# Building each panel's t on the Vector engine: half-sum and 32×32 block transposes replace the PE turn and the Scalar-engine strip copies, with t's buffers moved

A Trainium2 kernel in raw Bass, reviewed for correctness before it was run.

## The reference

~~~python
import numpy as np
import jax
import jax.numpy as jnp
def _softmax(x, axis=-1):
    return jax.nn.softmax(x, axis=axis)
def _gelu(x):
    return jax.nn.gelu(x, approximate=True)
def _silu(x):
    return jax.nn.silu(x)
def _sigmoid(x):
    return jax.nn.sigmoid(x)
def _layernorm(x, axis=-1, eps=1e-05):
    m = jnp.mean(x, axis=axis, keepdims=True)
    v = jnp.var(x, axis=axis, keepdims=True)
    return (x - m) / jnp.sqrt(v + eps)
def _scatter_add(tgt, idx, src, axis=0):
    return tgt.at[idx].add(src)
def _segment_sum(src, seg, n):
    return jax.ops.segment_sum(src, seg, n)
kernel_name = 'mk_adj_preln_d1_adj_r2_351932'
def setup_inputs(seed: int=0):
    np.random.seed(seed)
    _w = jnp.asarray
    def _rec_inputs():
        import jax
        import jax.numpy as jnp
        _gk = jax.random.key(seed)
        x = 0.0001732 + 1 * jax.random.normal(jax.random.fold_in(_gk, 1), (5120, 64), jnp.float32)
        _w = (1.0 + jnp.arange(5120, dtype=jnp.float32)) ** (-0.5)
        _w = _w / _w.mean()
        _pij = jnp.clip(0.00078125 * _w[:, None] * _w[None, :], 0.0, 1.0)
        _a = jax.random.uniform(jax.random.fold_in(_gk, 2), (5120, 5120)) < _pij
        _af = _a.astype(jnp.float32)
        _af = _af * jax.random.uniform(jax.random.fold_in(_gk, 3), (5120, 5120), jnp.float32, 0.05, 0.02)
        adj = _af
        return (x, adj)
    x, adj = _rec_inputs()
    def _L0_gnn_setup():
        import jax, jax.numpy as jnp
        import numpy as np
        N_USERS = 2048
        N_ITEMS = 3072
        EMB = 64
        LN_EPS = 1e-05
        key = jax.random.key(seed)
        ks = jax.random.split(key, 10)
        N = N_USERS + N_ITEMS
        ego = jax.random.normal(ks[0], (N, EMB), jnp.float32)
        adj = (jax.random.uniform(ks[1], (N, N), jnp.float32) < 0.01).astype(jnp.float32) * 0.02
        xav = float(np.sqrt(6.0 / (EMB + EMB)))
        W_u = jax.random.uniform(ks[2], (EMB, EMB), jnp.float32, -xav, xav)
        W_i = jax.random.uniform(ks[3], (EMB, EMB), jnp.float32, -xav, xav)
        diag_u = jax.random.uniform(ks[4], (N_USERS,), jnp.float32, 0.99, 1.01)
        diag_i = jax.random.uniform(ks[5], (N_ITEMS,), jnp.float32, 0.99, 1.01)
        par_u = jax.random.uniform(ks[6], (2,), jnp.float32, 0.0, 0.99)
        par_i = jax.random.uniform(ks[7], (2,), jnp.float32, 0.0, 0.99)
        ln_gamma = jnp.ones((EMB,), jnp.float32)
        ln_beta = jnp.zeros((EMB,), jnp.float32)
        return {'ego_embeddings': ego, 'adj': adj, 'W_u': W_u, 'diag_u': diag_u, 'par_u': par_u, 'W_i': W_i, 'diag_i': diag_i, 'par_i': par_i, 'ln_gamma': ln_gamma, 'ln_beta': ln_beta}
    _L0_gnn_all = _L0_gnn_setup()
    _L0_gnn_in = {k: v for k, v in _L0_gnn_all.items() if k in ('W_u', 'diag_u', 'par_u', 'W_i', 'diag_i', 'par_i', 'ln_gamma', 'ln_beta')}
    del _L0_gnn_all
    return {'x': x, 'adj': adj, 'L0_gnn_W_u': _L0_gnn_in['W_u'], 'L0_gnn_diag_u': _L0_gnn_in['diag_u'], 'L0_gnn_par_u': _L0_gnn_in['par_u'], 'L0_gnn_W_i': _L0_gnn_in['W_i'], 'L0_gnn_diag_i': _L0_gnn_in['diag_i'], 'L0_gnn_par_i': _L0_gnn_in['par_i'], 'L0_gnn_ln_gamma': _L0_gnn_in['ln_gamma'], 'L0_gnn_ln_beta': _L0_gnn_in['ln_beta']}
def reference(x, adj, L0_gnn_W_u, L0_gnn_diag_u, L0_gnn_par_u, L0_gnn_W_i, L0_gnn_diag_i, L0_gnn_par_i, L0_gnn_ln_gamma, L0_gnn_ln_beta):
    import jax
    import jax.numpy as jnp
    def _L0_gnn_ref(ego_embeddings, adj, W_u, diag_u, par_u, W_i, diag_i, par_i, ln_gamma, ln_beta):
        import jax, jax.numpy as jnp
        import numpy as np
        N_USERS = 2048
        N_ITEMS = 3072
        EMB = 64
        LN_EPS = 1e-05
        nu = diag_u.shape[0]
        res = ego_embeddings
        ego_u = ego_embeddings[:nu]
        ego_i = ego_embeddings[nu:]
        u = par_u[0] * par_u[1] * (diag_u[:, None] * ego_u @ W_u) + ego_u
        i = par_i[0] * par_i[1] * (diag_i[:, None] * ego_i @ W_i) + ego_i
        e = jnp.concatenate([u, i], axis=0)
        h = adj @ (adj.T @ e)
        mu = jnp.mean(h, axis=-1, keepdims=True)
        var = jnp.var(h, axis=-1, keepdims=True)
        out = (h - mu) * jax.lax.rsqrt(var + LN_EPS) * ln_gamma + ln_beta + res
        return out
    h = jnp.maximum(_layernorm(x, axis=-1), 0.0)
    x = x + _L0_gnn_ref(h, adj, L0_gnn_W_u, L0_gnn_diag_u, L0_gnn_par_u, L0_gnn_W_i, L0_gnn_diag_i, L0_gnn_par_i, L0_gnn_ln_gamma, L0_gnn_ln_beta)
    return x
_drawn_inputs = setup_inputs
def setup_inputs(seed=0):
    import zlib
    import numpy as np
    out = dict(_drawn_inputs(seed))
    spreads = {'L0_gnn_ln_gamma': (1.0, 0.2), 'L0_gnn_ln_beta': (0.0, 0.1)}
    factors = {'L0_gnn_diag_u': 8.0, 'L0_gnn_W_i': 2.924, 'L0_gnn_diag_i': 8.0}
    for name, (base, spread) in spreads.items():
        noise = np.random.default_rng([zlib.crc32(name.encode()), seed]).standard_normal(out[name].shape)
        drawn = base * np.exp(spread * noise) if base else spread * noise
        out[name] = jnp.asarray(drawn.astype(out[name].dtype))
    for name, factor in factors.items():
        out[name] = (out[name] * factor).astype(out[name].dtype)
    return out
~~~

## The kernel before

This version passed the check below.

~~~python
from contextlib import ExitStack
import concourse.bass as bass
from concourse import mybir
P = 128
N = 5120
D = 64
N_USERS = 2048
Q = 32
QUADRANTS = P // Q
ROWS = 1024
GROUPS = N // ROWS
GT = ROWS // P
HALF = GT // 2
WIDE = 256
PANELS = N // WIDE
LAST = PANELS - 1
BLOCKS = WIDE // P
STRIPS = WIDE // Q
TURNED = GROUPS - 1
LOADED = GROUPS - 1
TILES = N // P
USER_GROUPS = N_USERS // ROWS
BANK = 512
GAMMA = TILES + 4
SMALL = GAMMA + 2 * D + 2 * P
WARM = 4
LN_EPS = 1e-5
F32 = mybir.dt.float32
ALU = mybir.AluOpType
ACT = mybir.ActivationFunctionType
AX = mybir.AxisListType
def gnn_layer(nc, x, small, adj_rows, adj_cols, out):
    ctx = ExitStack()
    with ctx:
        def sb(name, shape):
            return ctx.enter_context(nc.sbuf_tensor(name, shape, F32))
        def ps(name, shape):
            return ctx.enter_context(nc.psum_tensor(name, shape, F32))
        def sem(name):
            return ctx.enter_context(nc.semaphore(name))
        natural = sb("natural", [P, 2, GROUPS, GT, WIDE])
        strips = sb("strips", [P, 2, STRIPS, TURNED, GT, Q])
        cols = sb("cols", [P, 2, 2, BLOCKS, BANK])
        xs = sb("xs", [P, TILES, D])
        e = sb("e", [P, TILES, D])
        ident = sb("ident", [P, P])
        centre = sb("centre", [P, 2, P])
        smalls = sb("smalls", [P, SMALL])
        diag_s = smalls[:, 0:TILES]
        par = smalls[:, TILES:TILES + 4].rearrange("p (n v) -> p n v", n=2)
        gamma_s = smalls[:, GAMMA:GAMMA + D]
        beta_s = smalls[:, GAMMA + D:GAMMA + 2 * D]
        wdiag = smalls[:, GAMMA + 2 * D:SMALL].rearrange("p (n c) -> p n c", n=2)
        eps = sb("eps", [P, 1])
        idle = sb("idle", [P, 1])
        centred = sb("centred", [P, 2, GT, D])
        squares = sb("squares", [P, 2, GT, D])
        scaled = sb("scaled", [P, 2, GT, D])
        h_in = sb("h_in", [P, 2, GT, D])
        total = sb("total", [P, 2, GT])
        var = sb("var", [P, 2, GT])
        rstd = sb("rstd", [P, 2, GT])
        rstd_diag = sb("rstd_diag", [P, 2, GT])
        across = sb("across", [P, 2, BANK])
        h_across = natural[:, 0, 0].rearrange("p t c -> p (t c)").rearrange("p (m k q i) -> p m k q i", m=TURNED,
                                                                            k=HALF, q=QUADRANTS)
        t_across = sb("t_across", [P, WIDE])
        t = sb("t", [P, 3, BLOCKS, D])
        t_strips = centred
        cols_last = natural[:, 0, 1].rearrange("p t c -> p (t c)").rearrange("p (s b c) -> p s b c", s=2, b=BLOCKS)
        h_acc = ps("h_acc", [P, GROUPS, BANK])
        t_acc = ps("t_acc", [P, 2, BANK])
        t_turned = ps("t_turned", [P, BANK])
        s_x = [sem(f"s_x{m}") for m in range(GROUPS)]
        s_small = sem("s_small")
        s_natural = [[sem(f"s_natural{a}{m}") for m in range(GROUPS)] for a in range(2)]
        s_cols = [sem(f"s_cols{a}") for a in range(2)]
        s_cols_last = sem("s_cols_last")
        s_eps = sem("s_eps")
        s_idle = sem("s_idle")
        s_zero = sem("s_zero")
        s_ident = sem("s_ident")
        s_centre_part = sem("s_centre_part")
        s_centre = sem("s_centre")
        s_scale = sem("s_scale")
        s_total = sem("s_total")
        s_centred = sem("s_centred")
        s_squares = sem("s_squares")
        s_var = sem("s_var")
        s_std = sem("s_std")
        s_rstd = sem("s_rstd")
        s_rstd_diag = sem("s_rstd_diag")
        s_dh = sem("s_dh")
        s_h = sem("s_h")
        s_dh_across = sem("s_dh_across")
        s_dh_copied = sem("s_dh_copied")
        s_dhw = sem("s_dhw")
        s_e = sem("s_e")
        s_res_part = sem("s_res_part")
        s_res = sem("s_res")
        s_first = sem("s_first")
        s_strips = sem("s_strips")
        s_t_across = sem("s_t_across")
        s_t_turned = sem("s_t_turned")
        s_t = sem("s_t")
        s_t_strips = sem("s_t_strips")
        s_loaded_done = sem("s_loaded_done")
        s_strips_done = sem("s_strips_done")
        s_strips_last = sem("s_strips_last")
        s_o_low = sem("s_o_low")
        s_o_high = sem("s_o_high")
        s_o_loaded = sem("s_o_loaded")
        s_o_centred = sem("s_o_centred")
        s_o_scaled = sem("s_o_scaled")
        s_o_added = sem("s_o_added")
        s_o_done = sem("s_o_done")
        s_out = sem("s_out")
        def middle_steps(eng, step):
            with eng.Fori(1, PANELS // 2 - 1) as i:
                step(2 * i, 0, i)
                step(2 * i + 1, 1, i)
            step(LAST - 1, 0, LAST // 2)
        def firsts(g, m):
            return GROUPS * g + m + 1
        def firsts_0(g, m):
            if g == 0:
                return (1, 3, 5, 7, 9)[m]
            return (2, 4, 6, 8, 10)[m]
        def out_banks(m):
            pair = (t_acc[:, 0:2], h_acc[:, 0:2], h_acc[:, 2:4], t_acc[:, 0:2], h_acc[:, 0:2])[m]
            return pair.rearrange("p n (k f c) -> p (n k) f c", k=2, f=2)
        def strips_across(half, q):
            return (h_across[:, 2 * half:2 * half + 2, :, q:q + 2].rearrange("p m k q i -> p q (m k) i"),
                    h_acc[:, q:q + 2, 2 * P * half:2 * P * (half + 1)].rearrange("p q (k i) -> p q k i", i=Q))
        def residual(m):
            return xs[:, rows_of(m), :].rearrange("p (s k) d -> p k s d", s=2)
        def rows_of(m):
            return slice(GT * m, GT * (m + 1))
        def by_tile(v, d=D):
            return v.unsqueeze(2).to_broadcast([P, GT, d])
        block = ctx.enter_context(nc.Block())
        @block.sync
        def _(sp):
            sp.dma_start(xs[:, 0:GT, :], x[:, 0:GT, :]).then_inc(s_x[0], 16)
            sp.dma_start(smalls[:], small).then_inc(s_small, 16)
            def load_natural(g, m):
                sp.dma_start(natural[:, g % 2, m].rearrange("p t c -> p (t c)"),
                             adj_rows[g, m]).then_inc(s_natural[g % 2][m], 16)
            def load_cols(g):
                sp.dma_start(cols[:, g % 2].rearrange("p s b c -> p (s b c)"),
                             adj_cols[g]).then_inc(s_cols[g % 2], 16)
            for m in range(GROUPS):
                for g in range(2):
                    load_natural(g, m)
            for g in range(2):
                load_cols(g)
            for g in range(2, PANELS):
                for m in range(GROUPS):
                    sp.wait_ge(s_first, firsts_0(g - 2, m) if g < 4 else firsts(g - 2, m))
                    if m < TURNED:
                        sp.wait_ge(s_strips, TURNED * (g - 2) + m + 1)
                    load_natural(g, m)
                if g < LAST:
                    sp.wait_ge(s_loaded_done, g - 1)
                    load_cols(g)
            sp.wait_ge(s_first, firsts(LAST - 1, 1))
            sp.wait_ge(s_strips, TURNED * (LAST - 1) + 2)
            sp.dma_start(cols_last.rearrange("p s b c -> p (s b c)"), adj_cols[LAST]).then_inc(s_cols_last, 16)
            for m in range(GROUPS):
                if m < LOADED:
                    sp.wait_ge(s_o_added, m + 1)
                else:
                    sp.wait_ge(s_o_done, 1)
                sp.dma_start(out[:, rows_of(m), :], xs[:, rows_of(m), :]).then_inc(s_out, 16)
            sp.wait_ge(s_out, 16 * GROUPS)
        @block.gpsimd
        def _(pool):
            nc.gpsimd.memset(eps[:], LN_EPS).then_inc(s_eps, 1)
            nc.gpsimd.memset(across[:], 0.0).then_inc(s_idle, 1)
            nc.gpsimd.memset(ident[:], 0.0).then_inc(s_zero, 1)
            pool.wait_ge(s_zero, 1)
            nc.gpsimd.affine_select(out=ident[:], in_=ident[:], compare_op=ALU.not_equal, fill=1.0, base=0,
                                    pattern=[[-1, P]], channel_multiplier=1).then_inc(s_ident, 1)
            nc.gpsimd.memset(centre[:, 0], 0.0).then_inc(s_zero, 1)
            for m in range(GROUPS):
                pool.wait_ge(s_h, m + 1)
                nc.gpsimd.tensor_tensor(xs[:, rows_of(m), :], xs[:, rows_of(m), :], h_in[:, m % 2],
                                        ALU.add).then_inc(s_res_part, 1)
            pool.wait_ge(s_small, 16)
            for m in range(GROUPS):
                pool.wait_ge(s_res_part, m + 1)
                nc.gpsimd.tensor_tensor(xs[:, rows_of(m), :], xs[:, rows_of(m), :],
                                        beta_s.unsqueeze(1).to_broadcast([P, GT, D]),
                                        ALU.add).then_inc(s_res, 1)
            pool.wait_ge(s_zero, 2)
            pool.wait_ge(s_res, GROUPS)
            for d in range(2):
                half = slice(D * d, D * (d + 1))
                nc.gpsimd.memset(centre[half, 0, half], -1.0 / D).then_inc(s_centre_part, 1)
            pool.wait_ge(s_centre_part, 2)
            nc.gpsimd.affine_select(out=centre[:, 0], in_=centre[:, 0], compare_op=ALU.not_equal, fill=1.0 - 1.0 / D,
                                    base=0, pattern=[[-1, P]], channel_multiplier=1).then_inc(s_centre, 1)
            pool.wait_ge(s_centre, 1)
            nc.gpsimd.tensor_tensor(centre[:, 1].rearrange("p (s d) -> p s d", s=2),
                                    centre[:, 0].rearrange("p (s d) -> p s d", s=2),
                                    gamma_s.unsqueeze(1).to_broadcast([P, 2, D]), ALU.mult).then_inc(s_centre, 1)
            for m in range(LOADED):
                pool.wait_ge(s_o_scaled, m + 1)
                nc.gpsimd.tensor_tensor(residual(m), scaled[:, m % 2].rearrange("p (k s) d -> p k s d", s=2),
                                        residual(m), ALU.add).then_inc(s_o_added, 1)
        @block.scalar
        def _(act):
            for m in range(1, GROUPS):
                act.dma_start(xs[:, rows_of(m), :], x[:, rows_of(m), :]).then_inc(s_x[m], 16)
            act.wait_ge(s_eps, 1)
            nc.scalar.activation(idle[:], eps[:], ACT.Sqrt)
            def square(n):
                act.wait_ge(s_centred, n + 1)
                if n >= 2:
                    act.wait_ge(s_var, n - 1)
                nc.scalar.activation(squares[:, n % 2], centred[:, n % 2], ACT.Square).then_inc(s_squares, 1)
            def std(n):
                act.wait_ge(s_var, n + 1)
                nc.scalar.activation(var[:, n % 2], var[:, n % 2], ACT.Sqrt, bias=eps[:],
                                     scale=1.0 / D).then_inc(s_std, 1)
            def layer_input(m, tiles):
                if tiles[0] == 0:
                    act.wait_ge(s_rstd, m + 1)
                    if m >= 2:
                        act.wait_ge(s_e, m - 1)
                        act.wait_ge(s_res_part, m - 1)
                for k in tiles:
                    last = nc.scalar.activation(h_in[:, m % 2, k], centred[:, m % 2, k], ACT.Relu,
                                                scale=rstd[:, m % 2, k:k + 1])
                if tiles[-1] == GT - 1:
                    last.then_inc(s_h, 1)
            def dh_across(m):
                act.wait_ge(s_dh_across, m + 1)
                if m >= 2:
                    act.wait_ge(s_dhw, m - 1)
                nc.scalar.copy(across[:, m % 2], h_acc[:, m]).then_inc(s_dh_copied, 1)
            def keep_t_across(g, a, done):
                act.wait_ge(s_first, done)
                if not (isinstance(g, int) and g == 0):
                    act.wait_ge(s_t_turned, g)
                nc.scalar.copy(t_across[:], t_acc[:, a, 0:WIDE]).then_inc(s_t_across, 1)
            def spread_t(g, a):
                act.wait_ge(s_t, g + 1)
                into_t = t[:, 2 if isinstance(g, int) and g == LAST else a]
                for c in range(QUADRANTS):
                    for q in range(QUADRANTS):
                        into = t_strips[Q * q:Q * (q + 1), a].rearrange("p (b c) d -> p b c d", c=QUADRANTS)
                        last = nc.scalar.copy(into[:, :, c], into_t[Q * c:Q * (c + 1)])
                last.then_inc(s_t_strips, 1)
            def step(g, a, half):
                keep_t_across(g, a, firsts(g, GROUPS - 1))
                spread_t(g, a)
            square(0)
            std(0)
            square(1)
            layer_input(0, range(6))
            dh_across(0)
            layer_input(0, range(6, GT))
            for m in range(1, GROUPS):
                std(m)
                if m + 1 < GROUPS:
                    square(m + 1)
                dh_across(m)
                layer_input(m, range(GT))
            for g in range(2):
                keep_t_across(g, g, firsts_0(g, GROUPS - 1))
            for g in range(2):
                spread_t(g, g)
            middle_steps(act, step)
            step(LAST, 1, LAST // 2)
            def square_out(m):
                n = GROUPS + m
                act.wait_ge(s_o_centred, m + 1)
                act.wait_ge(s_var, n - 1)
                nc.scalar.activation(squares[:, n % 2].rearrange("p (k s) d -> p k (s d)", s=2), out_banks(m)[:, :, 0],
                                     ACT.Square).then_inc(s_squares, 1)
                std(n)
            act.wait_ge(s_strips_last, 1)
            for half in range(2):
                nc.scalar.copy(*strips_across(half, 0)).then_inc(s_o_low, 1)
            for m in range(GROUPS):
                if m == LOADED:
                    act.wait_ge(s_loaded_done, PANELS)
                    nc.scalar.copy(across[:, 0], h_acc[:, LOADED]).then_inc(s_o_loaded, 1)
                square_out(m)
        @block.vector
        def _(dve):
            def row_sums(m):
                dve.wait_ge(s_x[m], 16)
                nc.vector.tensor_reduce(total[:, m % 2], xs[:, rows_of(m), :], AX.X, ALU.add).then_inc(s_total, 1)
            def centre_rows(m):
                dve.wait_ge(s_total, m + 1)
                if m >= 2:
                    dve.wait_ge(s_h, m - 1)
                nc.vector.scalar_tensor_tensor(centred[:, m % 2], by_tile(total[:, m % 2]), -1.0 / D,
                                               xs[:, rows_of(m), :], ALU.mult, ALU.add).then_inc(s_centred, 1)
            def sum_squares(n):
                dve.wait_ge(s_squares, n + 1)
                nc.vector.tensor_reduce(var[:, n % 2], squares[:, n % 2], AX.X, ALU.add).then_inc(s_var, 1)
            def inverse_deviation(n):
                dve.wait_ge(s_std, n + 1)
                nc.vector.reciprocal(rstd[:, n % 2], var[:, n % 2]).then_inc(s_rstd, 1)
                dve.wait_ge(s_rstd, n + 1)
                return by_tile(rstd[:, n % 2])
            def scaled_input(m):
                inverse_deviation(m)
                if m == 0:
                    dve.wait_ge(s_scale, 2)
                nc.vector.tensor_tensor(rstd_diag[:, m % 2], rstd[:, m % 2], diag_s[:, rows_of(m)],
                                        ALU.mult).then_inc(s_rstd_diag, 1)
                dve.wait_ge(s_rstd_diag, m + 1)
                if m >= 2:
                    dve.wait_ge(s_dh_across, m - 1)
                nc.vector.scalar_tensor_tensor(scaled[:, m % 2], centred[:, m % 2], 0.0, by_tile(rstd_diag[:, m % 2]),
                                               ALU.max, ALU.mult).then_inc(s_dh, 1)
            def embed(m):
                dve.wait_ge(s_dhw, m + 1)
                dve.wait_ge(s_h, m + 1)
                nc.vector.tensor_tensor(e[:, rows_of(m), :], h_acc[:, m].rearrange("p (k d) -> p k d", d=D),
                                        h_in[:, m % 2], ALU.add).then_inc(s_e, 1)
            def turn_strips(g, a, half, m):
                dve.wait_ge(s_natural[a][m], 16 * (half + 1))
                if not (isinstance(g, int) and g < 2):
                    dve.wait_ge(s_strips_done, g - 1)
                nc.vector.transpose(strips[:, a, :, m].rearrange("p c t i -> p t c i"),
                                    natural[:, a, m].rearrange("p t (c j) -> p t c j", j=Q)).then_inc(s_strips, 1)
            def keep_t(g, a, into):
                dve.wait_ge(s_t_turned, g + 1)
                nc.vector.tensor_reduce(t[:, into], t_turned[:, 0:2 * WIDE // 2].rearrange("p (b s d) -> p b d s",
                                                                                       b=BLOCKS, s=2),
                                        AX.X, ALU.add).then_inc(s_t, 1)
            def step(g, a, half):
                for m in range(TURNED):
                    turn_strips(g, a, half, m)
                keep_t(g, a, 2 if isinstance(g, int) and g == LAST else a)
            row_sums(0)
            centre_rows(0)
            dve.wait_ge(s_small, 16)
            for n, (lo, hi) in enumerate(((0, N_USERS // P), (N_USERS // P, TILES))):
                nc.vector.tensor_scalar(diag_s[:, lo:hi], diag_s[:, lo:hi], par[:, n, 0:1], par[:, n, 1:2],
                                        ALU.mult, ALU.mult).then_inc(s_scale, 1)
            row_sums(1)
            sum_squares(0)
            centre_rows(1)
            scaled_input(0)
            for m in range(GROUPS):
                if m + 2 < GROUPS:
                    row_sums(m + 2)
                if m + 1 < GROUPS:
                    sum_squares(m + 1)
                if m + 2 < GROUPS:
                    centre_rows(m + 2)
                embed(m)
                if m + 1 < GROUPS:
                    scaled_input(m + 1)
                if m >= 1:
                    turn_strips(0, 0, 0, m - 1)
            for g in range(2):
                keep_t(g, g, g)
            for m in range(TURNED):
                turn_strips(1, 1, 0, m)
            middle_steps(dve, step)
            step(LAST, LAST % 2, LAST // 2)
            dve.wait_ge(s_strips_last, 1)
            for half in range(2):
                nc.vector.tensor_copy(*strips_across(half, 2)).then_inc(s_o_high, 1)
            for m in range(GROUPS):
                sum_squares(GROUPS + m)
                r = inverse_deviation(GROUPS + m).rearrange("p (k s) d -> p k s d", s=2)
                if m >= 2:
                    dve.wait_ge(s_o_added, m - 1)
                nc.vector.tensor_tensor(scaled[:, m % 2].rearrange("p (k s) d -> p k s d", s=2),
                                        out_banks(m)[:, :, 1].rearrange("p k (s d) -> p k s d", s=2), r,
                                        ALU.mult).then_inc(s_o_scaled, 1)
            dve.wait_ge(s_o_scaled, GROUPS)
            dve.wait_ge(s_res, GROUPS)
            nc.vector.tensor_tensor(residual(LOADED), scaled[:, LOADED % 2].rearrange("p (k s) d -> p k s d", s=2),
                                    residual(LOADED), ALU.add).then_inc(s_o_done, 1)
        @block.tensor
        def _(pe):
            def dh_turn(m):
                if m == 0:
                    pe.wait_ge(s_ident, 1)
                pe.wait_ge(s_dh, m + 1)
                for b in range(HALF):
                    last = nc.tensor.transpose(h_acc[:, m, P * b:P * (b + 1)],
                                               scaled[:, m % 2, 2 * b:2 * b + 2, :].rearrange("p k d -> p (k d)"),
                                               ident[:])
                last.then_inc(s_dh_across, 1)
            def dh_weights(m):
                if m == 0:
                    pe.wait_ge(s_small, 16)
                pe.wait_ge(s_dh_copied, m + 1)
                for b in range(HALF):
                    last = nc.tensor.matmul(h_acc[:, m, P * b:P * (b + 1)], across[:, m % 2, P * b:P * (b + 1)],
                                            wdiag[:, int(m >= USER_GROUPS)], start=True, stop=True)
                last.then_inc(s_dhw, 1)
            def first(g, a, half, m, ks=range(HALF)):
                if ks[0] == 0:
                    pe.wait_ge(s_natural[a][m], 16 * (half + 1))
                for k in ks:
                    for s in range(2):
                        last = nc.tensor.matmul(t_acc[D * s:D * (s + 1), a, 0:WIDE], e[:, GT * m + HALF * s + k, :],
                                                natural[:, a, m, HALF * s + k],
                                                start=(m == 0 and k == 0),
                                                stop=(m == GROUPS - 1 and k == HALF - 1))
                if ks[-1] == HALF - 1:
                    last.then_inc(s_first, 1)
            def t_turn(g):
                pe.wait_ge(s_t_across, g + 1)
                if not (isinstance(g, int) and g == 0):
                    pe.wait_ge(s_t, g)
                for b in range(BLOCKS):
                    last = nc.tensor.transpose(t_turned[:, P * b:P * (b + 1)], t_across[:, P * b:P * (b + 1)],
                                               ident[:])
                last.then_inc(s_t_turned, 1)
            def second_loaded(g, a, half):
                if isinstance(g, int) and g == LAST:
                    pe.wait_ge(s_cols_last, 16)
                    lhs, rhs = t[:, 2], cols_last
                else:
                    pe.wait_ge(s_cols[a], 16 * (half + 1))
                    lhs, rhs = t[:, a], cols[:, a]
                pe.wait_ge(s_t, g + 1)
                for b in range(BLOCKS):
                    for s in range(2):
                        last = nc.tensor.matmul(h_acc[D * s:D * (s + 1), LOADED], lhs[:, b, :], rhs[:, s, b],
                                                start=(isinstance(g, int) and g == 0 and b == 0),
                                                stop=(isinstance(g, int) and g == LAST and b == BLOCKS - 1),
                                                skip_group_check=True)
                last.then_inc(s_loaded_done, 1)
            def second_strips(g, a):
                pe.wait_ge(s_strips, TURNED * (g + 1))
                pe.wait_ge(s_t_strips, g + 1)
                for c in range(STRIPS):
                    for q in range(QUADRANTS):
                        part = slice(Q * q, Q * (q + 1))
                        for s in range(2):
                            rows = strips[part, a, c, :, HALF * s:HALF * (s + 1)].rearrange("p m k i -> p m (k i)")
                            last = nc.tensor.matmul(h_acc[D * s:D * (s + 1), q],
                                                    t_strips[part, a, c, :], rows,
                                                    start=(isinstance(g, int) and g == 0 and c == 0),
                                                    stop=(isinstance(g, int) and g == LAST and c == STRIPS - 1),
                                                    skip_group_check=True)
                return last
            def step(g, a, half):
                for m in range(GROUPS):
                    first(g, a, half, m)
                if not isinstance(g, int):
                    second_loaded(g - 1, 1 - a, half - 1 + a)
                t_turn(g)
                second_strips(g - 1, 1 - a).then_inc(s_strips_done, 1)
            def out_turn(m):
                if m == 0:
                    pe.wait_ge(s_centre, 2)
                    pe.wait_ge(s_t_across, PANELS)
                if m == LOADED:
                    pe.wait_ge(s_o_loaded, 1)
                else:
                    half = 0 if m < 2 else 1
                    pe.wait_ge(s_o_low, half + 1)
                    pe.wait_ge(s_o_high, half + 1)
                if m == 1:
                    pe.wait_ge(s_o_low, 2)
                    pe.wait_ge(s_o_high, 2)
                if m >= 3:
                    pe.wait_ge(s_o_scaled, m - 2)
                for k in range(HALF):
                    part = across[:, 0, P * k:P * (k + 1)] if m == LOADED else h_across[:, m, k].rearrange(
                        "p q i -> p (q i)")
                    last = nc.tensor.matmul(out_banks(m)[:, k], part, centre[:], start=True, stop=True)
                last.then_inc(s_o_centred, 1)
            pe.wait_ge(s_idle, 1)
            for _ in range(WARM):
                for q in range(QUADRANTS):
                    part = slice(Q * q, Q * (q + 1))
                    for s in range(2):
                        nc.tensor.matmul(h_acc[D * s:D * (s + 1), q], across[part, 0, 0:D], across[part, 0, :],
                                         start=True, stop=True)
            dh_turn(0)
            dh_weights(0)
            for m in range(GROUPS):
                pe.wait_ge(s_e, m + 1)
                first(0, 0, 0, m)
                if m + 1 < GROUPS:
                    dh_turn(m + 1)
                    first(1, 1, 0, m, range(2))
                    dh_weights(m + 1)
                    first(1, 1, 0, m, range(2, HALF))
                else:
                    first(1, 1, 0, m)
            t_turn(0)
            t_turn(1)
            second_loaded(0, 0, 0)
            second_strips(0, 0).then_inc(s_strips_done, 1)
            middle_steps(pe, step)
            for m in range(GROUPS):
                first(LAST, 1, LAST // 2, m)
            t_turn(LAST)
            second_strips(LAST - 1, 0).then_inc(s_strips_done, 1)
            second_strips(LAST, 1).then_inc(s_strips_last, 1)
            second_loaded(LAST - 2, 1, LAST // 2 - 1)
            out_turn(0)
            out_turn(1)
            second_loaded(LAST - 1, 0, LAST // 2)
            out_turn(2)
            out_turn(3)
            second_loaded(LAST, 1, LAST // 2)
            out_turn(LOADED)
def kernel(x, adj, L0_gnn_W_u, L0_gnn_diag_u, L0_gnn_par_u, L0_gnn_W_i, L0_gnn_diag_i, L0_gnn_par_i,
           L0_gnn_ln_gamma, L0_gnn_ln_beta):
    import concourse.bacc as bacc
    import numpy as np
    from concourse.bass_utils import run_bass_kernel_spmd
    def tiles(v):
        v = np.asarray(v)
        return np.ascontiguousarray(np.swapaxes(v.reshape(TILES, P, *v.shape[1:]), 0, 1))
    by_rows = np.asarray(adj).reshape(GROUPS, GT, P, PANELS, WIDE)
    by_cols = np.asarray(adj)[ROWS * LOADED:].reshape(2, BANK, PANELS, BLOCKS, P)
    small = np.zeros((P, SMALL), np.float32)
    small[:, 0:TILES] = tiles(np.concatenate([np.asarray(L0_gnn_diag_u), np.asarray(L0_gnn_diag_i)]))
    for n, (w, v) in enumerate(((L0_gnn_W_u, L0_gnn_par_u), (L0_gnn_W_i, L0_gnn_par_i))):
        small[:, TILES + 2 * n:TILES + 2 * (n + 1)] = np.asarray(v)
        for d in range(2):
            at = GAMMA + 2 * D + P * n + D * d
            small[D * d:D * (d + 1), at:at + D] = np.asarray(w)
    small[:, GAMMA:GAMMA + D] = np.asarray(L0_gnn_ln_gamma)
    small[:, GAMMA + D:GAMMA + 2 * D] = np.asarray(L0_gnn_ln_beta)
    arrays = {
        "x": tiles(x),
        "small": small,
        "adj_rows": np.ascontiguousarray(by_rows.transpose(3, 0, 2, 1, 4)).reshape(PANELS, GROUPS, P, GT * WIDE),
        "adj_cols": np.ascontiguousarray(by_cols.transpose(2, 4, 0, 3, 1)).reshape(PANELS, P, 2 * BLOCKS * BANK),
    }
    nc = bacc.Bacc("TRN2", target_bir_lowering=False, num_devices=1)
    ins = [nc.dram_tensor(name, a.shape, F32, kind="ExternalInput").ap() for name, a in arrays.items()]
    out = nc.dram_tensor("out", (P, TILES, D), F32, kind="ExternalOutput").ap()
    gnn_layer(nc, *ins, out)
    got = run_bass_kernel_spmd(nc, [arrays], core_ids=[0]).results[0]["out"]
    return np.ascontiguousarray(np.swapaxes(got, 0, 1)).reshape(N, D)
~~~

## The change

The change takes the transpose of t off the Tensor engine and drops the sixteen small Scalar-engine copies per panel. The Scalar engine moves the upper half of `t_acc` down to partitions 0–63. The Vector engine adds the halves into a doubled `t_sum`, and eight block transposes write t in four rotated copies, so that every partition quadrant holds every strip of t. Both second products read those copies from buffers that the input layer norm has finished with, which keeps SBUF within its limit; dropping `t_turned` frees one PSUM bank.

~~~diff
--- before.py
+++ after.py
@@ -1,4 +1,5 @@
+import itertools
 from contextlib import ExitStack
 import concourse.bass as bass
 from concourse import mybir
 P = 128
@@ -63,15 +64,14 @@
         rstd_diag = sb("rstd_diag", [P, 2, GT])
         across = sb("across", [P, 2, BANK])
         h_across = natural[:, 0, 0].rearrange("p t c -> p (t c)").rearrange("p (m k q i) -> p m k q i", m=TURNED,
                                                                             k=HALF, q=QUADRANTS)
-        t_across = sb("t_across", [P, WIDE])
-        t = sb("t", [P, 3, BLOCKS, D])
-        t_strips = centred
+        t_high = sb("t_high", [D, WIDE])
+        t_sum = sb("t_sum", [D, BLOCKS, 2 * P])
+        t = [v.rearrange("p (b u) d -> p b u d", b=BLOCKS) for v in (centred[:, 0], centred[:, 1], h_in[:, 0])]
         cols_last = natural[:, 0, 1].rearrange("p t c -> p (t c)").rearrange("p (s b c) -> p s b c", s=2, b=BLOCKS)
         h_acc = ps("h_acc", [P, GROUPS, BANK])
         t_acc = ps("t_acc", [P, 2, BANK])
-        t_turned = ps("t_turned", [P, BANK])
         s_x = [sem(f"s_x{m}") for m in range(GROUPS)]
         s_small = sem("s_small")
         s_natural = [[sem(f"s_natural{a}{m}") for m in range(GROUPS)] for a in range(2)]
         s_cols = [sem(f"s_cols{a}") for a in range(2)]
@@ -99,12 +99,11 @@
         s_res_part = sem("s_res_part")
         s_res = sem("s_res")
         s_first = sem("s_first")
         s_strips = sem("s_strips")
-        s_t_across = sem("s_t_across")
-        s_t_turned = sem("s_t_turned")
+        s_t_high = sem("s_t_high")
+        s_t_sum = sem("s_t_sum")
         s_t = sem("s_t")
-        s_t_strips = sem("s_t_strips")
         s_loaded_done = sem("s_loaded_done")
         s_strips_done = sem("s_strips_done")
         s_strips_last = sem("s_strips_last")
         s_o_low = sem("s_o_low")
@@ -238,24 +237,15 @@
                 act.wait_ge(s_dh_across, m + 1)
                 if m >= 2:
                     act.wait_ge(s_dhw, m - 1)
                 nc.scalar.copy(across[:, m % 2], h_acc[:, m]).then_inc(s_dh_copied, 1)
-            def keep_t_across(g, a, done):
+            def keep_t_high(g, a, done):
                 act.wait_ge(s_first, done)
                 if not (isinstance(g, int) and g == 0):
-                    act.wait_ge(s_t_turned, g)
-                nc.scalar.copy(t_across[:], t_acc[:, a, 0:WIDE]).then_inc(s_t_across, 1)
-            def spread_t(g, a):
-                act.wait_ge(s_t, g + 1)
-                into_t = t[:, 2 if isinstance(g, int) and g == LAST else a]
-                for c in range(QUADRANTS):
-                    for q in range(QUADRANTS):
-                        into = t_strips[Q * q:Q * (q + 1), a].rearrange("p (b c) d -> p b c d", c=QUADRANTS)
-                        last = nc.scalar.copy(into[:, :, c], into_t[Q * c:Q * (c + 1)])
-                last.then_inc(s_t_strips, 1)
+                    act.wait_ge(s_t_sum, g)
+                nc.scalar.copy(t_high[:], t_acc[D:2 * D, a, 0:WIDE]).then_inc(s_t_high, 1)
             def step(g, a, half):
-                keep_t_across(g, a, firsts(g, GROUPS - 1))
-                spread_t(g, a)
+                keep_t_high(g, a, firsts(g, GROUPS - 1))
             square(0)
             std(0)
             square(1)
             layer_input(0, range(6))
@@ -267,11 +257,9 @@
                     square(m + 1)
                 dh_across(m)
                 layer_input(m, range(GT))
             for g in range(2):
-                keep_t_across(g, g, firsts_0(g, GROUPS - 1))
-            for g in range(2):
-                spread_t(g, g)
+                keep_t_high(g, g, firsts_0(g, GROUPS - 1))
             middle_steps(act, step)
             step(LAST, 1, LAST // 2)
             def square_out(m):
                 n = GROUPS + m
@@ -329,12 +317,22 @@
                     dve.wait_ge(s_strips_done, g - 1)
                 nc.vector.transpose(strips[:, a, :, m].rearrange("p c t i -> p t c i"),
                                     natural[:, a, m].rearrange("p t (c j) -> p t c j", j=Q)).then_inc(s_strips, 1)
             def keep_t(g, a, into):
-                dve.wait_ge(s_t_turned, g + 1)
-                nc.vector.tensor_reduce(t[:, into], t_turned[:, 0:2 * WIDE // 2].rearrange("p (b s d) -> p b d s",
-                                                                                       b=BLOCKS, s=2),
-                                        AX.X, ALU.add).then_inc(s_t, 1)
+                dve.wait_ge(s_t_high, g + 1)
+                if not (isinstance(g, int) and g == 0):
+                    dve.wait_ge(s_t, g)
+                low, high = (v.rearrange("p (b j) -> p b j", b=BLOCKS).unsqueeze(2).to_broadcast([D, BLOCKS, 2, P])
+                             for v in (t_acc[0:D, a, 0:WIDE], t_high[:]))
+                nc.vector.tensor_tensor(t_sum[:].rearrange("p b (n j) -> p b n j", n=2), low, high,
+                                        ALU.add).then_inc(s_t_sum, 1)
+                dve.wait_ge(s_t_sum, g + 1)
+                for d in range(D // Q):
+                    for q in range(QUADRANTS):
+                        last = nc.vector.transpose(t[into][Q * q:Q * (q + 1), :, :, Q * d:Q * (d + 1)],
+                                                   t_sum[Q * d:Q * (d + 1), :, Q * q:Q * q + P].rearrange(
+                                                       "p b (u j) -> p b u j", j=Q))
+                last.then_inc(s_t, 1)
             def step(g, a, half):
                 for m in range(TURNED):
                     turn_strips(g, a, half, m)
                 keep_t(g, a, 2 if isinstance(g, int) and g == LAST else a)
@@ -402,64 +400,60 @@
                 last.then_inc(s_dhw, 1)
             def first(g, a, half, m, ks=range(HALF)):
                 if ks[0] == 0:
                     pe.wait_ge(s_natural[a][m], 16 * (half + 1))
+                if m == 0 and not (isinstance(g, int) and g < 2):
+                    pe.wait_ge(s_t_sum, g - 1)
                 for k in ks:
                     for s in range(2):
                         last = nc.tensor.matmul(t_acc[D * s:D * (s + 1), a, 0:WIDE], e[:, GT * m + HALF * s + k, :],
                                                 natural[:, a, m, HALF * s + k],
                                                 start=(m == 0 and k == 0),
                                                 stop=(m == GROUPS - 1 and k == HALF - 1))
                 if ks[-1] == HALF - 1:
                     last.then_inc(s_first, 1)
-            def t_turn(g):
-                pe.wait_ge(s_t_across, g + 1)
-                if not (isinstance(g, int) and g == 0):
-                    pe.wait_ge(s_t, g)
-                for b in range(BLOCKS):
-                    last = nc.tensor.transpose(t_turned[:, P * b:P * (b + 1)], t_across[:, P * b:P * (b + 1)],
-                                               ident[:])
-                last.then_inc(s_t_turned, 1)
             def second_loaded(g, a, half):
                 if isinstance(g, int) and g == LAST:
                     pe.wait_ge(s_cols_last, 16)
-                    lhs, rhs = t[:, 2], cols_last
+                    lhs, rhs = t[2], cols_last
                 else:
                     pe.wait_ge(s_cols[a], 16 * (half + 1))
-                    lhs, rhs = t[:, a], cols[:, a]
+                    lhs, rhs = t[a], cols[:, a]
                 pe.wait_ge(s_t, g + 1)
                 for b in range(BLOCKS):
                     for s in range(2):
-                        last = nc.tensor.matmul(h_acc[D * s:D * (s + 1), LOADED], lhs[:, b, :], rhs[:, s, b],
+                        last = nc.tensor.matmul(h_acc[D * s:D * (s + 1), LOADED], lhs[:, b, 0, :], rhs[:, s, b],
                                                 start=(isinstance(g, int) and g == 0 and b == 0),
                                                 stop=(isinstance(g, int) and g == LAST and b == BLOCKS - 1),
                                                 skip_group_check=True)
                 last.then_inc(s_loaded_done, 1)
             def second_strips(g, a):
+                lhs = t[2 if isinstance(g, int) and g == LAST else a]
                 pe.wait_ge(s_strips, TURNED * (g + 1))
-                pe.wait_ge(s_t_strips, g + 1)
-                for c in range(STRIPS):
+                pe.wait_ge(s_t, g + 1)
+                for b, u in itertools.product(range(BLOCKS), range(QUADRANTS)):
                     for q in range(QUADRANTS):
                         part = slice(Q * q, Q * (q + 1))
+                        c = QUADRANTS * b + (q + u) % QUADRANTS
                         for s in range(2):
                             rows = strips[part, a, c, :, HALF * s:HALF * (s + 1)].rearrange("p m k i -> p m (k i)")
                             last = nc.tensor.matmul(h_acc[D * s:D * (s + 1), q],
-                                                    t_strips[part, a, c, :], rows,
-                                                    start=(isinstance(g, int) and g == 0 and c == 0),
-                                                    stop=(isinstance(g, int) and g == LAST and c == STRIPS - 1),
+                                                    lhs[part, b, u, :], rows,
+                                                    start=(isinstance(g, int) and g == 0 and b == 0 and u == 0),
+                                                    stop=(isinstance(g, int) and g == LAST and b == BLOCKS - 1
+                                                          and u == QUADRANTS - 1),
                                                     skip_group_check=True)
                 return last
             def step(g, a, half):
                 for m in range(GROUPS):
                     first(g, a, half, m)
                 if not isinstance(g, int):
                     second_loaded(g - 1, 1 - a, half - 1 + a)
-                t_turn(g)
                 second_strips(g - 1, 1 - a).then_inc(s_strips_done, 1)
             def out_turn(m):
                 if m == 0:
                     pe.wait_ge(s_centre, 2)
-                    pe.wait_ge(s_t_across, PANELS)
+                    pe.wait_ge(s_t_sum, PANELS)
                 if m == LOADED:
                     pe.wait_ge(s_o_loaded, 1)
                 else:
                     half = 0 if m < 2 else 1
@@ -493,16 +487,13 @@
                     dh_weights(m + 1)
                     first(1, 1, 0, m, range(2, HALF))
                 else:
                     first(1, 1, 0, m)
-            t_turn(0)
-            t_turn(1)
             second_loaded(0, 0, 0)
             second_strips(0, 0).then_inc(s_strips_done, 1)
             middle_steps(pe, step)
             for m in range(GROUPS):
                 first(LAST, 1, LAST // 2, m)
-            t_turn(LAST)
             second_strips(LAST - 1, 0).then_inc(s_strips_done, 1)
             second_strips(LAST, 1).then_inc(s_strips_last, 1)
             second_loaded(LAST - 2, 1, LAST // 2 - 1)
             out_turn(0)
~~~

## The check

The check is the build for the chip, then a run in the instruction-level simulator with its race detector on. The run must end, and the outputs must be finite and agree with the reference within bounds. The ways it can end:

A. it passes
B. a data race: two accesses to the same memory (SBUF, PSUM or DRAM) that nothing orders, a PSUM bank conflict among them
C. a semaphore race: a wait that different increments can meet, or an increment or clear that is not ordered with a wait and can change what the wait sees
D. deadlock or hang: instructions wait on each other for ever, whether the build finds the cycle, the simulator stops, or the run times out
E. NaN or inf turns up in an output or on the way
F. wrong values: finite, but they differ from the reference by more than the check allows
G. a read of memory that was never written or still holds another tile's data, or an access out of bounds
H. the build refuses the kernel: no space, an operand or instruction that the hardware rules do not allow, or a check of the builder such as low-precision accumulation
I. the chip stops the program with an error

## The review, before the run

**Layout.** The transposes give `t[32q+j, b, u, dd]` = `t_sum[dd, b, 32(q+u)+j]`. The doubled row makes this node `128b + 32((q+u)%4) + j`.
- `c = QUADRANTS * b + (q + u) % QUADRANTS` picks the matching strip, and over u each q meets every c once.
- Copy u=0 is natural order, which `lhs[:, b, 0, :]` needs.
- Transpose reads reach column 96+128=224 of 256, all of them written by the add.
- Start flags fall on b=u=0 only, once per (q, s). Safe.

**Operands.** The add has one PSUM and one SBUF input, both at partition 0, with three free dims as in the existing output multiply. The transposes also have three free dims, as `turn_strips` does. A 32-partition transpose into another quadrant is new here, but starts are multiples of 32 and blocks are 32×32.

**Space.** SBUF goes from about 210,900 to 211,400 bytes per partition. That is under the roughly 208 KiB (212,992) which the Trainium skill's SBUF page gives as usable. PSUM drops to 7 banks.

**t_acc.** PE writes bank a, ACT reads partitions 64–127, then DVE reads 0–63 after `dve.wait_ge(s_t_high, g + 1)`. Reuse at g waits `pe.wait_ge(s_t_sum, g - 1)`, which covers both readers of panel g-2. Safe.

**t_high, t_sum.** ACT waits `s_t_sum >= g` before overwriting `t_high`. DVE waits `s_t >= g` before overwriting `t_sum`, and `s_t_sum >= g+1` before reading it. Safe.

**Counts.** `s_t_high`, `s_t_sum` and `s_t` each rise once per panel from a single engine and reach 20. No wait exceeds that, and none depends on a later step. PE at g needs `s_t_sum >= g-1`, already implied by the preceding `second_strips(g-2)`. No cycle found.

**t[0], t[1] on `centred`.** Before `keep_t(0)`, `embed(4)` waits `s_h >= 5`, so ACT's last reads are done. DVE's own reads end in `scaled_input(4)`, which `embed(4)`'s wait for `s_dhw >= 5` covers, through `s_dh`, `s_dh_across` and `s_dh_copied`. In the loop, `turn_strips(g)` waits `s_strips_done >= g-1`. PE issues `second_loaded(g-2)` before `second_strips(g-2)`, so both readers are covered. At the end, `second_loaded(17)` still finds its data in t[1], because panel 19 uses t[2].

**t[2] on `h_in[:, 0]`.** This place deserves the least trust. Before the change, nothing wrote `h_in` after the input layer norm. Now `keep_t(LAST, 1, 2)` writes `h_in[:, 0]` from DVE. Its last earlier readers are:
- DVE `embed(4)`, whose `s_e` increment is carried back to DVE through PE's `s_first` and ACT's `s_t_high`.
- GPSIMD at m=4: `nc.gpsimd.tensor_tensor(xs[...], xs[...], h_in[:, m % 2], ALU.add).then_inc(s_res_part, 1)`, which raises `s_res_part` to 5.

Nothing carries that fifth increment to DVE in time:
- The only wait on `s_res_part` outside GPSIMD is ACT's `act.wait_ge(s_res_part, m - 1)`, at most 3. That covers m=0..2.
- `s_res` reaches DVE only in the final `dve.wait_ge(s_res, GROUPS)`, after the write.
- `s_centre` reaches PE in `out_turn(0)`, also after. `s_o_added` comes later still.
- `keep_t(LAST)` waits on `s_t_high`, `s_t` and `s_t_sum`. The strips before it wait on loads and `s_strips_done`. None of these depends on GPSIMD past its third residual add.
- GPSIMD is not in `middle_steps`, and no barrier crosses the block.

In time the two lie some eighteen panels apart, so values would come out right. Still, no semaphore path orders GPSIMD's read before DVE's write. A detector that follows ordering rather than clock time reports a write-after-read race on `h_in`. `dve.wait_ge(s_res_part, GROUPS)` before `keep_t(LAST)` would close it.

**Numerics.** fp32 throughout; the halves are still added once. No concern.

Chances: A 16%, B 73%, C 2%, D 2%, E 0.5%, F 2%, G 1%, H 3%, I 0.5%.

Forecast: B

## The result

The version failed with a data race.

~~~text
RaceCondition: Single-core race (core 0)
WRITE(h_in) without proper synchronization with prior op READ(h_in) which is Pool instruction #15, but this WRITE is only synchronized with Pool instructions through #13.
Prior Instruction I-385 :  PL TensorTensor wait:S[s_h]>=5 out=[dt.float32@xs_set+2048:[[2560, 128], [1, 512]]] in=[dt.float32@xs_set+2048:[[2560, 128], [1, 512]], dt.float32@h_in_set:[[1024, 128], [1, 512]]] op=AluOpType.add  update:S[s_res_part]++1
Current Instruction I-809 : DVE StreamTranspose wait:S[s_t_sum]>=20 out=[dt.float32@h_in_set:[[1024, 32], [64, 8], [1, 32]]] in=[dt.float32@t_sum_set:[[512, 32], [256, 2], [1, 128]]] 
~~~

## Why

**The fault.** The change removes `t`'s own SBUF tensor and places its three slots in buffers of the input layer norm: `t = [... for v in (centred[:, 0], centred[:, 1], h_in[:, 0])]`. The third slot is written once, by `keep_t(g, a, 2 if isinstance(g, int) and g == LAST else a)` at `g == LAST`. The Vector engine therefore writes `h_in[:, 0]` late in the kernel. Nothing orders that write after GPSIMD's last read of the same bytes.

**The two accesses in the message.**
- The prior instruction waits for `S[s_h]>=5`, so `m + 1 = 5` and `m = 4`. Its offset in `xs`, 2048, is 8 tiles × 4 groups × 64, which agrees. Since `4 % 2 = 0`, it reads `h_in[:, 0]`. This is the last trip of GPSIMD's first residual loop.
- The current instruction waits for `S[s_t_sum]>=20`, so `g + 1 = 20` and `g = LAST = 19`. It reads `t_sum` from partition 0, columns 0 to 127 of each block, and writes 32 partitions from 0. That is the first transpose, with `d = 0` and `q = 0`.

**What orders GPSIMD before the Vector engine.** The fifth `s_res_part` increment is the only direct signal that the `m = 4` read is over.
- The Scalar engine waits `act.wait_ge(s_res_part, m - 1)` for `m >= 2`, so the largest value it waits for is 3. The Vector engine inherits this through `s_h` in `embed(4)`. It covers the GPSIMD trips 0, 1 and 2.
- The later GPSIMD signals `s_res`, `s_centre` and `s_o_added` reach other engines only after the write: in the last residual add, in `out_turn(0)`, and in the output loop and the stores.
- `keep_t(LAST)` waits for `s_t_high`, `s_t` and `s_t_sum`. The steps before it wait for loads and `s_strips_done`. None of these depends on trip 3 or 4.

The tool reports synchronisation through Pool instruction #13 and the read at #15. The gap of two equals trips 3 and 4 if each trip is one instruction, with its wait attached as printed. Numbered back from trip 4 at #15, trip 2 is then #13. The absolute numbering before the loop is not shown.

**Why the earlier version was sound here.** There, `h_in` had no writer after `layer_input(4)`. The wait for `m - 1` was needed only to reuse a slot two trips later. The last two reads, `m = 3` and `m = 4`, needed no release. The new alias added a later writer of slot 0, on another engine, without adding a release for `m = 4`.

**What is not involved.** The other two slots, on `centred`, have only the Scalar and Vector engines as readers of their layer-norm contents. `embed(4)` waits for `s_h` to reach 5, which closes the Scalar engine's reads. The message reports no fault in the half-sum, the rotated layout, the `t_acc` reuse wait or the new semaphores; `s_t_sum` stands in it as the wait carried by the writing transpose.

**Repair.** No repair is shown. A small one is `dve.wait_ge(s_res_part, GROUPS)` before the Vector engine's `step(LAST, LAST % 2, LAST // 2)` (not run). Only GPSIMD raises `s_res_part`, it reaches exactly 5, and up to its fifth increment GPSIMD's stream waits for nothing beyond `s_zero >= 1` and `s_h >= 5`. By the code, the wait therefore cannot be met early or close a cycle. It adds a real ordering edge, so by the code it orders the reported pair, and it covers all eight transposes that follow on that engine.

**Not settled.** The run stopped at this race. It does not show whether later accesses are clean or whether the output would agree with the reference.

## On a chip

Harm is possible in principle: the Trainium skill's page "Trainium Architecture — The Big Picture" says engines run independently and that unsynchronised access to the same memory is a real hazard, so a late GPSIMD add would put values of t into the residual of the last row group. By the code, that add's own wait is `s_h >= 5`, while the write waits for the whole first product of panel 19, so a wrong value looks unlikely. No chip run or timing is shown.

## The review in hindsight

The review was right in letter and in cause. The deciding step was to list every earlier reader of the bytes that `t[2]` took over, and then to follow each of GPSIMD's signals to the point where the Vector engine could learn of it. It found that the Scalar engine's wait is "at most 3. That covers m=0..2", which fits the two-instruction gap between #13 and #15 in the message. It also saw that `s_res`, `s_centre` and `s_o_added` all arrive after the write.

It treated the long distance in time as no substitute for a semaphore path, and the tool judged the same way. It took the slots on `centred` separately; by the code no GPSIMD instruction reads them, and the message does not name them. Its remark that "values would come out right" rests on that distance alone and was not shown by a run.

## What to carry to other kernels

When a change places new data in a buffer that an earlier phase has finished with, list every engine that read or wrote the old contents and look for a wait that carries each one's last access to the new writer. A double-buffer wait such as `m - 1` releases slots only for the reuses inside its own loop; it does not cover the reads of the last two trips, so check what other path orders them before a later writer. Distance in time is not ordering: the race detector here reported a pair that was far apart in the program.
